# Earlier key path for the next unit in the attention loop: reordered key projection, rotation, variances and key scaling across the tensor, vector and scalar engines

A Trainium2 kernel in raw Bass, reviewed for correctness before it was run.

## The reference

~~~python
import numpy as np
import jax
import jax.numpy as jnp
def _softmax(x, axis=-1):
    return jax.nn.softmax(x, axis=axis)
def _gelu(x):
    return jax.nn.gelu(x, approximate=True)
def _silu(x):
    return jax.nn.silu(x)
def _sigmoid(x):
    return jax.nn.sigmoid(x)
def _layernorm(x, axis=-1, eps=1e-05):
    m = jnp.mean(x, axis=axis, keepdims=True)
    v = jnp.var(x, axis=axis, keepdims=True)
    return (x - m) / jnp.sqrt(v + eps)
def _scatter_add(tgt, idx, src, axis=0):
    return tgt.at[idx].add(src)
def _segment_sum(src, seg, n):
    return jax.ops.segment_sum(src, seg, n)
kernel_name = 'mk_cond_resid_d4_seqx_r8_0f8b9c'
def setup_inputs(seed: int=0):
    np.random.seed(seed)
    _w = jnp.asarray
    def _rec_inputs():
        import jax
        import jax.numpy as jnp
        _rk = jax.random.key(seed)
        x = -0.000125 + 0.9999 * jax.random.normal(jax.random.fold_in(_rk, 1), (8, 128, 512), jnp.float32)
        _lenS = 128 - jax.random.randint(jax.random.fold_in(_rk, 7), (8,), 0, max(1, 128 // 4) + 1, jnp.int32)
        _lenS2 = 128 - jax.random.randint(jax.random.fold_in(_rk, 8), (8,), 0, max(1, 128 // 4) + 1, jnp.int32)
        itok_B_0_23 = jax.random.randint(jax.random.fold_in(_rk, 11), (8,), 0, 24, jnp.int32)
        itok_B_0_15 = jax.random.randint(jax.random.fold_in(_rk, 12), (8,), 0, 16, jnp.int32)
        itok_B_3_7 = jax.random.randint(jax.random.fold_in(_rk, 13), (8,), 3, 8, jnp.int32)
        itok_Bx16_0_63 = jax.random.randint(jax.random.fold_in(_rk, 14), (8, 16), 0, 64, jnp.int32)
        itok_B_207_1644 = jax.random.randint(jax.random.fold_in(_rk, 15), (8,), 207, 1645, jnp.int32)
        return (x, itok_B_0_23, itok_B_0_15, itok_B_3_7, itok_Bx16_0_63, itok_B_207_1644)
    x, itok_B_0_23, itok_B_0_15, itok_B_3_7, itok_Bx16_0_63, itok_B_207_1644 = _rec_inputs()
    def _L0_cond_setup():
        import jax, jax.numpy as jnp
        import numpy as np
        R = 16
        ALPHA = 32
        SCALING = ALPHA / R
        SLOTS = 32
        IN_F = 512
        OUT_F = 512
        B, T = (8, 128)
        key = jax.random.key(seed)
        k1, k2, k3, k4, k5, k6 = jax.random.split(key, 6)
        x = jax.random.normal(k1, (B, T, IN_F), dtype=jnp.float32)
        adapter_mapping = jax.random.randint(k2, (B,), 0, SLOTS, dtype=jnp.int32)
        W = jax.random.normal(k3, (OUT_F, IN_F), dtype=jnp.float32) * 0.02
        b = jax.random.normal(k4, (OUT_F,), dtype=jnp.float32) * 0.02
        lora_As = jax.random.normal(k5, (SLOTS, IN_F, R), dtype=jnp.float32) * 0.02
        lora_Bs = jax.random.normal(k6, (SLOTS, R, OUT_F), dtype=jnp.float32) * 0.02
        return {'x': x, 'adapter_mapping': adapter_mapping, 'W': W, 'b': b, 'lora_As': lora_As, 'lora_Bs': lora_Bs}
    _L0_cond_all = _L0_cond_setup()
    _L0_cond_in = {k: v for k, v in _L0_cond_all.items() if k in ('W', 'b', 'lora_As', 'lora_Bs')}
    del _L0_cond_all
    def _L1_cond_setup():
        import jax, jax.numpy as jnp
        import numpy as np
        MAX_LORAS = 16
        IN, OUT = (512, 512)
        B, S = (8, 256)
        key = jax.random.key(seed)
        k1, k2, k3 = jax.random.split(key, 3)
        x = jax.random.normal(k1, (B, S, IN), dtype=jnp.float32)
        adapter_ids = jax.random.randint(k2, (B,), 0, MAX_LORAS)
        weight = jax.random.normal(k3, (MAX_LORAS, OUT, IN), dtype=jnp.float32) * 0.02
        return {'x': x, 'adapter_ids': adapter_ids, 'weight': weight}
    _L1_cond_all = _L1_cond_setup()
    _L1_cond_in = {k: v for k, v in _L1_cond_all.items() if k in ('weight',)}
    del _L1_cond_all
    def _L2_cond_setup():
        import jax, jax.numpy as jnp
        import numpy as np
        RANK = 16
        ALPHA = 16.0
        SCALING = ALPHA / RANK
        N_ADAPTERS = 8
        IN_F = 512
        OUT_F = 512
        BATCH = 4
        SEQ = 256
        key = jax.random.key(seed)
        kx, ka, kb, ki = jax.random.split(key, 4)
        x = jax.random.normal(kx, (BATCH, SEQ, IN_F), dtype=jnp.float32)
        A = jax.random.normal(ka, (N_ADAPTERS, OUT_F, RANK), dtype=jnp.float32) * 0.02
        B = jax.random.normal(kb, (N_ADAPTERS, RANK, IN_F), dtype=jnp.float32) * 0.02
        adapter_ids = jax.random.randint(ki, (BATCH,), 0, N_ADAPTERS, dtype=jnp.int32)
        return {'x': x, 'A': A, 'B': B, 'adapter_ids': adapter_ids}
    _L2_cond_all = _L2_cond_setup()
    _L2_cond_in = {k: v for k, v in _L2_cond_all.items() if k in ('A', 'B')}
    del _L2_cond_all
    def _L3_cond_setup():
        import jax, jax.numpy as jnp
        import numpy as np
        B, S, HID = (4, 128, 512)
        D, HQ, HK = (128, 32, 8)
        PAGES, PSIZE, NPP = (64, 32, 16)
        THETA = 10000.0
        EPS = 1e-06
        SCALE = 1.0 / float(np.sqrt(D))
        def _rmsnorm(t, w):
            var = jnp.mean(t * t, axis=-1, keepdims=True)
            return t * jax.lax.rsqrt(var + EPS) * w
        def _rope(t, pos):
            inv_freq = 1.0 / THETA ** (jnp.arange(0, D, 2, dtype=jnp.float32) / D)
            freqs = pos[..., None].astype(jnp.float32) * inv_freq
            cos = jnp.cos(freqs)[:, :, None, :]
            sin = jnp.sin(freqs)[:, :, None, :]
            t1, t2 = (t[..., :D // 2], t[..., D // 2:])
            return jnp.concatenate([t1 * cos - t2 * sin, t2 * cos + t1 * sin], axis=-1)
        key = jax.random.key(seed)
        ks = jax.random.split(key, 10)
        x = jax.random.normal(ks[0], (B, S, HID), jnp.float32)
        Wq = jax.random.normal(ks[1], (HQ * D, HID), jnp.float32) * 0.02
        Wk = jax.random.normal(ks[2], (HK * D, HID), jnp.float32) * 0.02
        Wv = jax.random.normal(ks[3], (HK * D, HID), jnp.float32) * 0.02
        Wo = jax.random.normal(ks[4], (HID, HQ * D), jnp.float32) * 0.02
        q_norm_w = jax.random.uniform(ks[5], (D,), jnp.float32)
        k_norm_w = jax.random.uniform(ks[6], (D,), jnp.float32)
        k_cache = jax.random.normal(ks[7], (PAGES, PSIZE, HK, D), jnp.float32)
        v_cache = jax.random.normal(ks[8], (PAGES, PSIZE, HK, D), jnp.float32)
        block_table = jnp.arange(B * NPP, dtype=jnp.int32).reshape(B, NPP)
        cache_seqlens = jax.random.randint(ks[9], (B,), 0, 475).astype(jnp.int32)
        return dict(x=x, Wq=Wq, Wk=Wk, Wv=Wv, Wo=Wo, q_norm_w=q_norm_w, k_norm_w=k_norm_w, k_cache=k_cache, v_cache=v_cache, block_table=block_table, cache_seqlens=cache_seqlens)
    _L3_cond_all = _L3_cond_setup()
    _L3_cond_in = {k: v for k, v in _L3_cond_all.items() if k in ('Wq', 'Wk', 'Wv', 'Wo', 'q_norm_w', 'k_norm_w', 'k_cache', 'v_cache')}
    del _L3_cond_all
    return {'x': x, 'itok_B_0_23': itok_B_0_23, 'itok_B_0_15': itok_B_0_15, 'itok_B_3_7': itok_B_3_7, 'itok_Bx16_0_63': itok_Bx16_0_63, 'itok_B_207_1644': itok_B_207_1644, 'L0_cond_W': _L0_cond_in['W'], 'L0_cond_b': _L0_cond_in['b'], 'L0_cond_lora_As': _L0_cond_in['lora_As'], 'L0_cond_lora_Bs': _L0_cond_in['lora_Bs'], 'L1_cond_weight': _L1_cond_in['weight'], 'L2_cond_A': _L2_cond_in['A'], 'L2_cond_B': _L2_cond_in['B'], 'L3_cond_Wq': _L3_cond_in['Wq'], 'L3_cond_Wk': _L3_cond_in['Wk'], 'L3_cond_Wv': _L3_cond_in['Wv'], 'L3_cond_Wo': _L3_cond_in['Wo'], 'L3_cond_q_norm_w': _L3_cond_in['q_norm_w'], 'L3_cond_k_norm_w': _L3_cond_in['k_norm_w'], 'L3_cond_k_cache': _L3_cond_in['k_cache'], 'L3_cond_v_cache': _L3_cond_in['v_cache']}
def reference(x, itok_B_0_23, itok_B_0_15, itok_B_3_7, itok_Bx16_0_63, itok_B_207_1644, L0_cond_W, L0_cond_b, L0_cond_lora_As, L0_cond_lora_Bs, L1_cond_weight, L2_cond_A, L2_cond_B, L3_cond_Wq, L3_cond_Wk, L3_cond_Wv, L3_cond_Wo, L3_cond_q_norm_w, L3_cond_k_norm_w, L3_cond_k_cache, L3_cond_v_cache):
    import jax
    import jax.numpy as jnp
    def _L0_cond_ref(x, adapter_mapping, W, b, lora_As, lora_Bs):
        import jax, jax.numpy as jnp
        import numpy as np
        R = 16
        ALPHA = 32
        SCALING = ALPHA / R
        SLOTS = 32
        IN_F = 512
        OUT_F = 512
        B, T = (8, 128)
        base_out = jnp.einsum('bti,oi->bto', x, W) + b
        A = lora_As[adapter_mapping]
        Bm = lora_Bs[adapter_mapping]
        lora_h = jnp.einsum('bti,bir->btr', x, A)
        lora_out = jnp.einsum('btr,bro->bto', lora_h, Bm)
        return base_out + lora_out * SCALING
    def _L1_cond_ref(x, adapter_ids, weight):
        import jax, jax.numpy as jnp
        import numpy as np
        MAX_LORAS = 16
        IN, OUT = (512, 512)
        B, S = (8, 256)
        w = weight[adapter_ids]
        return jnp.einsum('bsi,boi->bso', x, w)
    def _L2_cond_ref(x, A, B, adapter_ids):
        import jax, jax.numpy as jnp
        import numpy as np
        RANK = 16
        ALPHA = 16.0
        SCALING = ALPHA / RANK
        N_ADAPTERS = 8
        IN_F = 512
        OUT_F = 512
        BATCH = 4
        SEQ = 256
        B_sel = B[adapter_ids]
        A_sel = A[adapter_ids]
        Bx = jnp.einsum('bni,bri->bnr', x, B_sel)
        out = jnp.einsum('bnr,bor->bno', Bx, A_sel)
        return out * SCALING
    def _L3_cond_ref(x, Wq, Wk, Wv, Wo, q_norm_w, k_norm_w, k_cache, v_cache, block_table, cache_seqlens):
        import jax, jax.numpy as jnp
        import numpy as np
        B, S, HID = (4, 128, 512)
        D, HQ, HK = (128, 32, 8)
        PAGES, PSIZE, NPP = (64, 32, 16)
        THETA = 10000.0
        EPS = 1e-06
        SCALE = 1.0 / float(np.sqrt(D))
        def _rmsnorm(t, w):
            var = jnp.mean(t * t, axis=-1, keepdims=True)
            return t * jax.lax.rsqrt(var + EPS) * w
        def _rope(t, pos):
            inv_freq = 1.0 / THETA ** (jnp.arange(0, D, 2, dtype=jnp.float32) / D)
            freqs = pos[..., None].astype(jnp.float32) * inv_freq
            cos = jnp.cos(freqs)[:, :, None, :]
            sin = jnp.sin(freqs)[:, :, None, :]
            t1, t2 = (t[..., :D // 2], t[..., D // 2:])
            return jnp.concatenate([t1 * cos - t2 * sin, t2 * cos + t1 * sin], axis=-1)
        bsz, seqlen, _ = x.shape
        q = jnp.einsum('bsd,ed->bse', x, Wq).reshape(bsz, seqlen, HQ, D)
        k = jnp.einsum('bsd,ed->bse', x, Wk).reshape(bsz, seqlen, HK, D)
        v = jnp.einsum('bsd,ed->bse', x, Wv).reshape(bsz, seqlen, HK, D)
        q = _rmsnorm(q, q_norm_w)
        k = _rmsnorm(k, k_norm_w)
        pos = cache_seqlens[:, None] + jnp.arange(seqlen)[None, :]
        q = _rope(q, pos)
        k = _rope(k, pos)
        L = NPP * PSIZE
        kc = k_cache[block_table].reshape(bsz, L, HK, D)
        vc = v_cache[block_table].reshape(bsz, L, HK, D)
        k_all = jnp.concatenate([kc, k], axis=1)
        v_all = jnp.concatenate([vc, v], axis=1)
        valid_c = jnp.arange(L)[None, :] < cache_seqlens[:, None]
        valid = jnp.concatenate([valid_c, jnp.ones((bsz, seqlen), dtype=bool)], axis=1)
        rep = HQ // HK
        k_all = jnp.repeat(k_all, rep, axis=2)
        v_all = jnp.repeat(v_all, rep, axis=2)
        scores = jnp.einsum('bqhd,bkhd->bhqk', q, k_all) * SCALE
        scores = jnp.where(valid[:, None, None, :], scores, -1e+30)
        probs = jax.nn.softmax(scores, axis=-1)
        o = jnp.einsum('bhqk,bkhd->bqhd', probs, v_all)
        o = o.reshape(bsz, seqlen, HQ * D)
        return jnp.einsum('bse,de->bsd', o, Wo)
    x = x + _L0_cond_ref(x, itok_B_0_23, L0_cond_W, L0_cond_b, L0_cond_lora_As, L0_cond_lora_Bs)
    x = x + _L1_cond_ref(x, itok_B_0_15, L1_cond_weight)
    x = x + _L2_cond_ref(x, L2_cond_A, L2_cond_B, itok_B_3_7)
    x = x + _L3_cond_ref(x, L3_cond_Wq, L3_cond_Wk, L3_cond_Wv, L3_cond_Wo, L3_cond_q_norm_w, L3_cond_k_norm_w, L3_cond_k_cache, L3_cond_v_cache, itok_Bx16_0_63, itok_B_207_1644)
    return x
_drawn_inputs = setup_inputs
def setup_inputs(seed=0):
    import zlib
    import numpy as np
    out = dict(_drawn_inputs(seed))
    spreads = {}
    factors = {'L0_cond_b': 3.297,
     'L3_cond_Wk': 24.888,
     'L3_cond_Wv': 34.433,
     'L3_cond_q_norm_w': 3.367,
     'L3_cond_k_norm_w': 22.362,
     'L3_cond_k_cache': 8.0,
     'L3_cond_v_cache': 8.0}
    for name, (base, spread) in spreads.items():
        noise = np.random.default_rng([zlib.crc32(name.encode()), seed]).standard_normal(out[name].shape)
        drawn = base * np.exp(spread * noise) if base else spread * noise
        out[name] = jnp.asarray(drawn.astype(out[name].dtype))
    for name, factor in factors.items():
        out[name] = (out[name] * factor).astype(out[name].dtype)
    return out
~~~

## The kernel before

This version passed the check below.

Parts that the change does not touch are left out, as marked.

~~~python
from contextlib import ExitStack
import numpy as np
import concourse.bass as bass
from concourse import mybir
ALU = mybir.AluOpType
ACT = mybir.ActivationFunctionType
F32 = mybir.dt.float32
F32R = mybir.dt.float32r
I32 = mybir.dt.int32
P = 128
B = 8
HID = 512
KT = HID // P
RANK = 16
STACK = 96
HIGH, LOW, AGAIN = 0, 32, 64
SLOTS0, SLOTS1, SLOTS2 = 32, 16, 8
HQ, HK, D = 32, 8, 128
GROUP = HQ // HK
PAGES, PSIZE, NPP = 64, 32, 16
CACHE = NPP * PSIZE
CCH = CACHE // P
CH = CCH + 1
KEYS = CACHE + P
ROWS_PER_PAGE = PSIZE // CCH
UNITS = HK * B
WQKV = GROUP * D + 2 * D
WCOLS = KT * WQKV + GROUP * HID
WCH = WCOLS // B
AHEAD = B + 1
BLOCK = 32
NB = P // BLOCK
THETA = 10000.0
EPS = 1e-06
SCALE = 1.0 / float(np.sqrt(D))
LORA_SCALE = 2.0
NEG = -1e30
TWO_PI = 2.0 * np.pi
TURN_A = 6.28125
TURN_B = float(np.float32(np.round((TWO_PI - TURN_A) * 2.0**21) / 2.0**21))
TURN_C = float(TWO_PI - TURN_A - TURN_B)
ROUND_MAGIC = 1.5 * 2.0**23
PI_BELOW = float(np.nextafter(np.float32(np.pi), np.float32(0.0)))
def build(nc, x, x_t, ids0, ids1, ids2, table, lens, w0_t, bias0, lora_a, lora_b, w1_t, w2_b, w2_a,
          w_qkvo, q_norm, k_norm, k_rows, v_rows, inv_freq, row_in_table, ident_in, out):
    ctx = ExitStack()
    with ctx:
        def sem(name):
            return ctx.enter_context(nc.semaphore(name))
        def sb(name, shape, dt=F32, scope=ctx):
            return scope.enter_context(nc.sbuf_tensor(name, shape, dt))
        def pb(name, shape, scope=ctx):
            return scope.enter_context(nc.psum_tensor(name, shape, F32))
# ... lines 54 to 71 left out
        blocks_dram = nc.dram_tensor("blocks_placed", [2 * NB, BLOCK, NB, CH * 2 * BLOCK], F32).ap()
        xt_dram = nc.dram_tensor("xt_split", [B, P, 2, HID], F32).ap()
# ... lines 74 to 89 left out
        with ExitStack() as p1:
# ... lines 91 to 141 left out
            def psem(name):
                return ctx.enter_context(nc.semaphore(name))
# ... lines 144 to 163 left out
        with ExitStack() as p2:
# ... lines 165 to 195 left out
            def psem(name):
                return ctx.enter_context(nc.semaphore(name))
            mask_set = psem("mask_set")
            q_proj, kv_proj = psem("q_proj"), psem("kv_proj")
            sq_done, var_done, rstd_done, gain_done = (psem(s) for s in ("sq_done", "var_done", "rstd_done", "gain_done"))
            key_rotated = psem("key_rotated")
# ... lines 202 to 212 left out
            MIDDLE = KEYS - (512 - P)
            CUTS = ((KEYS - MIDDLE, KEYS), (0, KEYS - MIDDLE)), ((0, MIDDLE), (MIDDLE, KEYS))
            def keys_of(kt, u, lo, hi):
                return kt[:, bass.ds((u & 1) * KEYS + lo, hi - lo)]
            PAIR = 2 * P
# ... lines 218 to 234 left out
            with nc.Block() as block:
                @block.sync
                def _(sp):
# ... lines 238 to 302 left out
                    def next_input(u):
                        sp.wait_ge(kv_proj, u)
                        sp.nop(nofuse=True)
                        sp.dma_start(x_s[:, :, :].bitcast(F32), xt_dram[bass.ds(u & 7, 1), :, :, :].rearrange("a p s c -> p (a s) c")).then_inc(x_s_in, 16)
# ... lines 307 to 358 left out
                def _(pool):
# ... lines 360 to 458 left out
                    def last_values(u):
# ... lines 460 to 463 left out
                        nc.gpsimd.indirect_dma_start(
                            v_raw[:, :], None, v_rows, bass.IndirectOffsetOnAxis(v_row[:, 0:1], axis=0)).then_inc(v_in, 16)
                    def step(n, weights, keys, last, first=False, second=False):
                        if not first:
                            move_new_value(n - 1, not second)
                            if last:
                                last_values(n)
                            elif not second:
                                next_values(n - 1)
                        if weights:
                            pool.wait_ge(w_rounded, n + AHEAD + 1)
                            weight_low(n + AHEAD, w_raw[:, 0, :]).then_inc(w_split, 1)
                        if not last:
                            sum_queries(n + 1)
                            norm_factors(n + 1)
# ... lines 479 to 494 left out
                def _(act):
# ... lines 496 to 598 left out
                            act.wait_ge(var_done, u)
                        for h in heads:
                            square(ps_q[:, h * D:(h + 1) * D], h)
                    def key_squares(u):
                        act.wait_ge(kv_proj, u + 1)
                        square(ps_kv[:, 0:D], GROUP)
                    def scale_key(u):
                        act.wait_ge(key_summed, u + 1)
                        act.wait_ge(rstd_done, u + 1)
                        nc.scalar.activation(rot[:, GROUP, :], key_sum[:, :], ACT.Copy, scale=rstd[:, GROUP:GROUP + 1]).then_inc(key_scaled, 1)
                    def cached_high(u, first=False, bank=ps_x[:, :]):
                        act.wait_ge(kc_turned, u + 1)
                        if not first:
                            act.wait_ge(scores, GROUP * (u - 1))
                        copy(keys_of(kt_hi, u, 0, CACHE), bank).then_inc(kc_hi_out, 1)
                    def rotated_high(u):
                        act.wait_ge(rot_turned, u + 1)
                        copy(qt_hi[:, :], ps_q[:, :])
                        copy(keys_of(kt_hi, u, CACHE, KEYS), ps_kv[:, 2 * D:3 * D]).then_inc(qt_hi_out, 1)
                    def out_high(u, pair, first=False):
                        act.wait_ge(pv_done, 2 * u + pair + 1)
                        if not first:
                            act.wait_ge(out_proj, u)
                        copy(ot_hi[:, pair * PAIR:(pair + 1) * PAIR], ps_o[pair][:, 0:PAIR]).then_inc(ot_hi_out, 1)
                    def new_value(u, first=False):
                        if not first:
                            act.wait_ge(vn_moved, u - 1)
                        copy(next_value(u), ps_kv[:, D:2 * D]).then_inc(vn_out, 1)
                    def exps(n, h):
                        act.wait_ge(low_done, GROUP * n + h + 1)
                        nc.scalar.activation(prob[:, h, :], prob[:, h, :], ACT.Exp, bias=low[:, h:h + 1], scale=-1.0,
                                             accum_out=total[:, h:h + 1]).then_inc(exp_done, 1)
                    def normalize(n, h):
                        act.wait_ge(inv_done, GROUP * n + h + 1)
                        nc.scalar.activation(prob[:, h, :], prob[:, h, :], ACT.Copy, scale=inv[:, h:h + 1]).then_inc(prob_done, 1)
                    def place_rest(n, first=False):
                        act.wait_ge(blocks_out, 32 * (n + 1))
                        if not first:
                            act.wait_ge(pv_done, 2 * n)
                        for j in range(NB // 2, NB):
                            place_rows(act, j)
                    def keep_turned(pair, i, turned):
                        act.wait_ge(last_turned, turned)
                        copy(last_home(pair, i), last_banks[pair][i]).then_inc(last_kept_act, 1)
                    def step(n, last, head=True, out=True, first=False, third=False):
                        if head:
                            out_high(n - 2, 1, first=first)
                        if out:
                            place_rest(n - 1, first=not head)
                        exps(n, 0)
                        exps(n, 1)
                        normalize(n, 0)
                        normalize(n, 1)
                        if not last:
                            query_squares(n + 1, range(GROUP))
                            key_squares(n + 1)
                            new_value(n + 1, first=not out)
                        if third:
                            third_turned(B - 1)
                            store(B - 1)
                        exps(n, 2)
                        exps(n, 3)
                        if not last:
                            scale_key(n + 1)
                        normalize(n, 2)
                        normalize(n, 3)
                        if not last:
                            cached_high(n + 1, first=not out)
                            rotated_high(n + 1)
                        if last:
                            keep_turned(0, 0, 1)
                            keep_turned(0, 2, 3)
                        if out:
                            out_high(n - 1, 0, first=not head)
                    query_squares(0, range(GROUP), first=True)
                    key_squares(0)
                    new_value(0, first=True)
                    second_low_rank(B - 2)
                    scale_key(0)
                    last_factor_high(B // 2 - 1, 1)
                    cached_high(0, first=True, bank=ps_s[:, 0:512])
                    rotated_high(0)
                    second_turned(B - 1)
                    third_turned(B - 2)
                    second_low_rank(B - 1)
                    store(B - 2)
                    step(0, False, head=False, out=False, third=True)
                    step(1, False, head=False)
                    step(2, False, first=True)
                    with act.Fori(3, UNITS - 1) as n:
                        step(n, False)
                    step(UNITS - 1, True)
                    out_high(UNITS - 2, 1)
                    keep_turned(1, 0, 4)
                    out_high(UNITS - 1, 0)
                    out_high(UNITS - 1, 1)
                @block.tensor
                def _(pe):
                    def turn(dst, src, done):
                        for k in range(KT):
                            mm = nc.tensor.transpose(dst[:, k * P:(k + 1) * P], src[:, k * P:(k + 1) * P], ident[:, :])
                        mm.then_inc(done, 1)
                    def three(dst, lhs, rhs, first, final):
                        (lh, ll), (rh, rl) = lhs, rhs
                        nc.tensor.matmul(dst, lh, rh, start=first, stop=False)
                        nc.tensor.matmul(dst, lh, rl, start=False, stop=False)
                        return nc.tensor.matmul(dst, ll, rh, start=False, stop=final)
                    def base(e, at, first=False, free=None):
                        pe.wait_ge(xt_lo_out, e + 1)
                        if free is not None:
                            pe.wait_ge(x1_out, free)
                        for k in range(KT):
                            if first:
                                pe.wait_ge(w0_lo_out, k + 1)
                            cut = slice(k * P, (k + 1) * P)
                            mm = three(ps_l0[at][:, :], (xbt_hi[:, cut], xbt_lo[:, cut]), (w0_hi[:, k, :], w0_lo[:, k, :]), k == 0, False)
                        mm.then_inc(base_done, 1)
                    def lora_in(i, s):
                        at = slot(s)
                        pe.wait_ge(ab0_in[at], 64 * turns_of_slot(i, s))
                        for k in range(KT):
                            mm = nc.tensor.matmul(ps_h0, a0[:, at, k, :], xbt[:, at, k * P:(k + 1) * P],
                                                  start=(k == 0), stop=(k == KT - 1))
                        mm.then_inc(h0_done, 1)
# ... lines 723 to 783 left out
                    def project_queries(u, first=False):
# ... lines 785 to 788 left out
                        project(ps_q[:, :], u, 0, GROUP * D).then_inc(q_proj, 1)
                    def project_new_key(u, first=False):
                        if not first:
                            pe.wait_ge(vn_out, u)
                        project(ps_kv[:, 0:2 * D], u, GROUP * D, 2 * D).then_inc(kv_proj, 1)
                    def turn_cached(u, bank=ps_x[:, :]):
                        pe.wait_ge(k_in, 16 * (u + 1))
# ... lines 796 to 822 left out
                        pe.wait_ge(vn_moved, u + 1)
                        pe.wait_ge(pt_in, 16 * NB * (u + 1))
                        if not first:
                            pe.wait_ge(ot_lo_out, 2 * u)
                        for pair in (0, 1):
                            if pair == 1 and not first:
                                pe.wait_ge(y_added, u)
                            for c in range(CH):
                                v = v_home[:, c * D:(c + 1) * D] if c < CCH else v_new[:, :]
                                mm = nc.tensor.matmul(ps_o[pair][:, 0:PAIR], v, turned_probs(c, pair),
                                                      start=c == 0, stop=c == CH - 1)
                            mm.then_inc(pv_done, 1)
                    def turn_last(pair):
                        pe.wait_ge(prob_done, GROUP * (UNITS - 1) + 2 * pair + 2)
                        if pair == 1:
                            pe.wait_ge(low_done, GROUP * UNITS)
                        for c in range(CH):
                            bank = last_banks[pair][c // 2]
                            for h in (0, 1):
                                at = (c % 2) * PAIR + h * P
                                mm = nc.tensor.transpose(bank[:, at:at + P], prob[:, 2 * pair + h, c * P:(c + 1) * P], ident[:, :])
                            if c % 2 or c == CH - 1:
                                mm.then_inc(last_turned, 1)
                    def last_values():
                        u = UNITS - 1
                        pe.wait_ge(v_in, 16 * u)
                        pe.wait_ge(vn_moved, u + 1)
                        pe.wait_ge(ot_lo_out, 2 * u)
                        for pair in (0, 1):
                            pe.wait_ge(last_kept_act, 2 + pair)
                            pe.wait_ge(last_kept_dve, 1 + 2 * pair)
                            if pair == 1:
                                pe.wait_ge(y_added, u)
                            for c in range(CH):
                                v = v_raw[:, c * D:(c + 1) * D] if c < CCH else v_new[:, :]
                                at = (pair * CH + c) * PAIR
                                mm = nc.tensor.matmul(ps_o[pair][:, 0:PAIR], v, last_probs[:, at:at + PAIR],
                                                      start=c == 0, stop=c == CH - 1)
                            mm.then_inc(pv_done, 1)
                    def put_last():
                        u = UNITS - 1
                        for h in range(GROUP):
                            pe.wait_ge(ot_lo_out, 2 * u + 1 + h // 2)
                            ot = ot_hi[:, h * P:(h + 1) * P], ot_lo[:, h * P:(h + 1) * P]
                            mm = three(ps_x[:, :], ot, weight_rows(u, KT * WQKV + h * HID, HID), h == 0, h == GROUP - 1)
                        mm.then_inc(out_proj, 1)
                    def put_out(u):
                        pe.wait_ge(ot_lo_out, 2 * u + 2)
                        for h in range(GROUP):
                            ot = ot_hi[:, h * P:(h + 1) * P], ot_lo[:, h * P:(h + 1) * P]
                            mm = three(ps_o1[:, :], ot, weight_rows(u, KT * WQKV + h * HID, HID), h == 0, h == GROUP - 1)
                        mm.then_inc(out_proj, 1)
                    def step(n, last, out=True, pv=True, third=False):
                        pe.wait_ge(qt_lo_out, n + 1)
                        pe.wait_ge(kc_lo_out, n + 1)
                        score_pair(n, 0)
                        if third:
                            layer_2_out(B - 1, slot(B - 1))
                        if not last:
                            project_queries(n + 1)
                        score_pair(n, 1)
                        if third:
                            third_turn(B - 1)
                        if not last:
                            project_new_key(n + 1)
                        if out:
                            put_out(n - 2)
                        if not last:
                            turn_cached(n + 1)
                            turn_rotated(n + 1)
                        if last:
                            turn_last(0)
                        if pv:
                            values(n - 1, first=not out, beside=last)
                    def first_unit():
                        pe.wait_ge(w_split, B)
                        project_queries(0, first=True)
                        project_new_key(0, first=True)
                    base(0, 0, first=True)
                    lora_in(0, 0)
                    lora_out(0, 0)
                    pe.wait_ge(ident_in_place, 16)
                    layers(0, 0, l2=False, t3=False, first=True)
                    layers(0, 1, t3=False)
                    layers(1, 0, third=True)
                    layers(1, 1)
                    with pe.Fori(2, B // 2 - 1) as i:
                        layers(i, 0)
                        layers(i, 1)
                    layers(B // 2 - 1, 0)
                    layers(B // 2 - 1, 1, l0=False, units=first_unit)
                    turn_cached(0, ps_s[:, 0:512])
                    turn_rotated(0)
                    pe.wait_ge(x2_out, B)
                    turn(ps_t2, x2[:, slot(B - 1), :], t2_done)
                    third_turn(B - 2)
                    layer_2_in(B // 2 - 1, 1)
                    step(0, False, out=False, pv=False, third=True)
                    step(1, False, out=False)
                    with pe.Fori(2, UNITS - 1) as n:
                        step(n, False)
                    step(UNITS - 1, True)
                    turn_last(1)
                    put_out(UNITS - 2)
                    last_values()
                    put_last()
                @block.vector
                def _(dve):
                    def rest(dst, src, high):
                        return nc.vector.tensor_tensor(dst, src, high.bitcast(F32), ALU.subtract)
                    def input_low(i, s):
                        dve.wait_ge(xt_hi_out, 2 * i + s + 1)
                        rest(xbt_lo[:, :], xbt[:, slot(s), :], xbt_hi[:, :]).then_inc(xt_lo_out, 1)
                    def third_turned(e):
                        dve.wait_ge(t3_hi, e + 1)
                        rest(x3t[:, 1, :], ps_t3[:, :], x3t[:, 0, :]).then_inc(t3_lo, 1)
                    def first_factor_low(i, s):
                        at = slice(AGAIN, STACK)
                        dve.wait_ge(b0_hi_out, 2 * i + s + 1)
                        rest(b0_split[at, :], b0[at, slot(s), :], b0_split[at, :]).then_inc(b0_lo_out, 1)
                    def last_factor_low(i, s):
                        at = slice(AGAIN, STACK)
                        dve.wait_ge(a2_hi_out, 2 * i + s + 1)
                        rest(a2_split[at, :], a2[at, slot(s), :], a2_split[at, :]).then_inc(a2_lo_out, 1)
                    def lora_low(e):
# ... lines 948 to 991 left out
                        dve.wait_ge(x2_out, t + 1)
                        if l0:
                            first_sum(i, s + 1)
                        if l2:
                            third_sum(t - 1, slot(s - 1), first=second)
                            keep_sum(t - 1)
                    nc.vector.memset(b0[:, :, :], 0.0)
                    nc.vector.memset(a2[:, :, :], 0.0)
                    nc.vector.memset(h0[:, :].bitcast(F32), 0.0)
                    nc.vector.memset(h2[:, :].bitcast(F32), 0.0).then_inc(stacks_set, 1)
                    dve.wait_ge(stacks_set, 1)
                    nc.vector.memset(h0[HIGH:HIGH + RANK + 1, :].bitcast(F32), 1.0)
                    nc.vector.memset(h0[AGAIN:AGAIN + RANK + 1, :].bitcast(F32), 1.0).then_inc(stacks_set, 1)
                    input_low(0, 0)
                    for k in range(KT):
                        dve.wait_ge(w0_hi_out, k + 1)
                        rest(w0_lo[:, k, :], w0_raw[:, k, :], w0_hi[:, k, :]).then_inc(w0_lo_out, 1)
                    first_factor_low(0, 0)
                    lora_low(0)
                    first_sum(0, 0)
                    input_low(0, 1)
                    dve.wait_ge(tables_in, 16 * 6)
                    nc.vector.tensor_scalar(tab8[:, :], tab_i[:, :], float(ROWS_PER_PAGE), None, ALU.mult).then_inc(tab8_set, 1)
                    dve.wait_ge(tab8_set, 1)
                    nc.vector.tensor_tensor(
                        row_id[:, :].rearrange("p (g b) -> p g b", g=HK), part_row[:, :].rearrange("p (g b) -> p g b", g=HK),
                        tab8[:, :].rearrange("p (g b) -> p g b", g=1).broadcast_to([P, HK, B]), ALU.add).then_inc(row_id_set, 1)
                    layers(0, 0, l2=False, t3=False)
                    layers(0, 1, t3=False, second=True)
                    layers(1, 0)
                    layers(1, 1)
                    layers(2, 0)
                    def rest(dst, src, high):
                        return nc.vector.tensor_tensor(dst, src, high.bitcast(F32), ALU.subtract)
                    def set_mask(u):
                        nc.vector.tensor_scalar(mask[:, 0:CACHE], pos[:, :], len_f[:, bass.ds(u & 7, 1)], NEG,
                                                ALU.is_ge, ALU.mult).then_inc(mask_set, 1)
                    def swap(src, heads):
                        return src.rearrange("p (h s d) -> p h s d", h=heads, s=2)
                    def halves(u, table, heads):
                        for o in (0, D // 2):
                            yield slice(o, o + D // 2), slice(D // 2 - o, D - o), table[:, bass.ds(u & 7, 1), o:o + D // 2].broadcast_to([P, heads, D // 2])
                    def rotate_queries(u, first=False):
                        dve.wait_ge(q_proj, u + 1)
                        if not first:
                            dve.wait_ge(q_summed, u)
                        q = ps_q[:, :].rearrange("p (h d) -> p h d", h=GROUP)
                        nc.vector.tensor_tensor(rot_a[:, 0:GROUP, :], q, cos_q[:, bass.ds(u & 7, 1), :].broadcast_to([P, GROUP, D]), ALU.mult)
                    def rotate_queries_rest(u):
                        q = ps_q[:, :].rearrange("p (h d) -> p h d", h=GROUP)
                        for here, there, sines in halves(u, sin_q, GROUP):
                            ins = nc.vector.tensor_tensor(rot_b[:, 0:GROUP, here], q[:, :, there], sines, ALU.mult)
                        ins.then_inc(q_rotated, 1)
                    def variances(u, first=False):
                        dve.wait_ge(sq_done, (GROUP + 1) * (u + 1))
                        dve.wait_ge(vn_out, u + 1)
                        if not first:
                            dve.wait_ge(rstd_done, u)
                        nc.vector.tensor_scalar(var[:, :], sq[:, :], 1.0 / D, EPS, ALU.mult, ALU.add).then_inc(var_done, 1)
                    def rotate_key(u, first=False):
                        if not first:
                            dve.wait_ge(key_scaled, u)
                        key = ps_kv[:, 0:D].rearrange("p (h d) -> p h d", h=1)
                        nc.vector.tensor_tensor(rot_a[:, GROUP:, :], key, cos_k[:, bass.ds(u & 7, 1), :], ALU.mult)
                        for here, there, sines in halves(u, sin_k, 1):
                            ins = nc.vector.tensor_tensor(rot_b[:, GROUP:, here], key[:, :, there], sines, ALU.mult)
                        ins.then_inc(key_rotated, 1)
                        dve.wait_ge(key_rotated, u + 1)
                        nc.vector.tensor_tensor(key_sum[:, :], rot_a[:, GROUP, :], rot_b[:, GROUP, :], ALU.add).then_inc(key_summed, 1)
                    def gains(u, first=False):
                        dve.wait_ge(rstd_done, u + 1)
                        nc.vector.tensor_scalar(q_gain[:, :], rstd[:, 0:GROUP], -SCALE, None, ALU.mult).then_inc(gain_done, 1)
                    def weights_high(n):
                        dve.wait_ge(w_raw_in, 16 * (n + 1))
                        weight_high(nc.vector.tensor_copy, n + AHEAD, w_raw[:, 0, :]).then_inc(w_rounded, 1)
                    def cached_low(u, bank=ps_x[:, :]):
                        dve.wait_ge(kc_hi_out, u + 1)
                        rest(keys_of(kt_lo, u, 0, CACHE), bank, keys_of(kt_hi, u, 0, CACHE)).then_inc(kc_lo_out, 1)
                    def rotated_low(u):
                        dve.wait_ge(qt_hi_out, u + 1)
                        rest(qt_lo[:, :], ps_q[:, :], qt_hi[:, :])
                        rest(keys_of(kt_lo, u, CACHE, KEYS), ps_kv[:, 2 * D:3 * D], keys_of(kt_hi, u, CACHE, KEYS)).then_inc(qt_lo_out, 1)
                    def out_low(u, pair):
                        dve.wait_ge(ot_hi_out, 2 * u + pair + 1)
                        half = slice(pair * PAIR, (pair + 1) * PAIR)
                        rest(ot_lo[:, half], ps_o[pair][:, 0:PAIR], ot_hi[:, half]).then_inc(ot_lo_out, 1)
                    def lowest(n, h):
                        dve.wait_ge(scores, GROUP * n + h + 1)
                        dve.nop(nofuse=True)
                        nc.vector.tensor_tensor_reduce(
                            out=prob[:, h, :], in0=ps_s[:, score_slot(h):score_slot(h) + KEYS], in1=mask[:, :], scale=q_gain[:, h:h + 1], scalar=3.0e38,
                            op0=ALU.add, op1=ALU.min, accum_out=low[:, h:h + 1]).then_inc(low_done, 1)
                    def inverse(n, h):
                        dve.wait_ge(exp_done, GROUP * n + h + 1)
                        nc.vector.reciprocal(inv[:, h:h + 1], total[:, h:h + 1]).then_inc(inv_done, 1)
                    def keep_turned(pair, i, turned):
                        dve.wait_ge(last_turned, turned)
                        dve.wait_ge(blocks_out, 32 * (UNITS - 1))
                        nc.vector.tensor_copy(last_home(pair, i), last_banks[pair][i]).then_inc(last_kept_dve, 1)
                    def add_out(u, bank=ps_o1):
                        dve.wait_ge(out_proj, u + 1)
                        yb = y[:, bass.ds(u & 7, 1), :].rearrange("p a c -> p (a c)")
                        nc.vector.tensor_tensor(yb, bank[:, :], yb, ALU.add).then_inc(y_added, 1)
                    def turn_blocks(n, h, first=False):
                        dve.wait_ge(prob_done, GROUP * n + h + 1)
                        if h == 0 and not first:
                            dve.wait_ge(blocks_out, 32 * n)
                        nc.vector.transpose(blocks[:, h // 2, :, :, h % 2, :].rearrange("p j c q -> p c j q"),
                                            prob[:, h, :].rearrange("p (c j k) -> p c j k", c=CH, j=NB)).then_inc(blocks_turned, 1)
                    def step(n, weights, last, head=True, out=True, first=False):
                        if head:
                            out_low(n - 2, 1)
                        dve.wait_ge(mask_set, n + 1)
                        dve.wait_ge(gain_done, n + 1)
                        if not first:
                            dve.wait_ge(blocks_turned, GROUP * n)
                        lowest(n, 0)
                        lowest(n, 1)
                        if weights:
                            weights_high(n)
                        inverse(n, 0)
                        inverse(n, 1)
                        if not last:
                            rotate_queries(n + 1)
                            rotate_queries_rest(n + 1)
                        if first:
                            third_sum(B - 1, slot(B - 1))
                            keep_sum(B - 1)
                        lowest(n, 2)
                        lowest(n, 3)
                        if first:
                            third_turned(B - 1)
                        if not last:
                            turn_blocks(n, 0, first)
                            variances(n + 1)
                            rotate_key(n + 1)
                            turn_blocks(n, 1)
                        inverse(n, 2)
                        inverse(n, 3)
                        if head:
                            add_out(n - 2)
                        if last:
                            keep_turned(0, 1, 2)
                        else:
                            turn_blocks(n, 2)
                            turn_blocks(n, 3)
                            cached_low(n + 1)
                            rotated_low(n + 1)
                            gains(n + 1)
                        if out:
                            out_low(n - 1, 0)
                        if not last:
                            dve.wait_ge(low_done, GROUP * (n + 1))
                            set_mask(n + 1)
                    def query_tables():
                        dve.wait_ge(trig_done, 1)
                        rotary_tables(wq_row, wq_signed, cos_q, sin_q)
                    def key_tables():
                        rotary_tables(wk_row, wk_signed, cos_k, sin_k)
                    query_tables()
                    layers(2, 1)
                    key_tables()
                    layers(B // 2 - 1, 0, input_next=False)
                    third_turned(B - 3)
                    last_factor_low(B // 2 - 1, 0)
                    dve.wait_ge(tables_set, 2)
                    rotate_queries(0, first=True)
                    rotate_queries_rest(0)
                    variances(0, first=True)
                    rotate_key(0, first=True)
                    second_low_rank_low(B - 2)
                    gains(0)
                    second_sum(B - 1, slot(B - 1))
                    cached_low(0, ps_s[:, 0:512])
                    dve.wait_ge(x2_out, B)
                    third_sum(B - 2, slot(B - 2))
                    keep_sum(B - 2)
                    rotated_low(0)
                    third_turned(B - 2)
                    last_factor_low(B // 2 - 1, 1)
                    second_low_rank_low(B - 1)
                    dve.wait_ge(h2_lo_out, B)
                    nc.vector.memset(mask[:, CACHE:], 0.0)
                    set_mask(0)
                    step(0, True, False, head=False, out=False, first=True)
                    step(1, True, False, head=False)
                    with dve.Fori(2, UNITS - AHEAD) as n:
                        step(n, True, False)
                    with dve.Fori(UNITS - AHEAD, UNITS - 1) as n:
                        step(n, False, False)
                    step(UNITS - 1, False, True)
                    out_low(UNITS - 2, 1)
                    keep_turned(1, 1, 5)
                    keep_turned(1, 2, 6)
                    add_out(UNITS - 2)
                    out_low(UNITS - 1, 0)
                    out_low(UNITS - 1, 1)
                    add_out(UNITS - 1, ps_x)
def kernel(x, itok_B_0_23, itok_B_0_15, itok_B_3_7, itok_Bx16_0_63, itok_B_207_1644, L0_cond_W, L0_cond_b,
# ... lines 1191 to 1239 left out
    for name, a in arrays.items():
        a = np.ascontiguousarray(a)
        sent[f"{name}_dram"] = a
        args.append(nc.dram_tensor(f"{name}_dram", a.shape, mybir.dt.from_np(a.dtype), kind="ExternalInput").ap())
    args.append(nc.dram_tensor("out_dram", (B, P, HID), F32, kind="ExternalOutput").ap())
# ... lines 1245 to 1248 left out
~~~

## The change

The change starts the next unit's key work inside the current unit, before the second pair of heads is scored. The tensor engine projects key and value right after the queries. The vector engine turns the first head's blocks, rotates the key and forms the variances before `lowest(n, 2)`, and the scalar engine scales the key before `exps(n, 2)`. `rotate_key` gains its own wait on `kv_proj`, so the rotation no longer has to sit behind the variances and can overlap the scalar engine's squares.

~~~diff
--- before.py
+++ after.py
@@ -655,12 +655,12 @@
                             new_value(n + 1, first=not out)
                         if third:
                             third_turned(B - 1)
                             store(B - 1)
+                        if not last:
+                            scale_key(n + 1)
                         exps(n, 2)
                         exps(n, 3)
-                        if not last:
-                            scale_key(n + 1)
                         normalize(n, 2)
                         normalize(n, 3)
                         if not last:
                             cached_high(n + 1, first=not out)
@@ -879,13 +879,13 @@
                         if third:
                             layer_2_out(B - 1, slot(B - 1))
                         if not last:
                             project_queries(n + 1)
+                        if not last:
+                            project_new_key(n + 1)
                         score_pair(n, 1)
                         if third:
                             third_turn(B - 1)
-                        if not last:
-                            project_new_key(n + 1)
                         if out:
                             put_out(n - 2)
                         if not last:
                             turn_cached(n + 1)
@@ -1048,8 +1048,9 @@
                         if not first:
                             dve.wait_ge(rstd_done, u)
                         nc.vector.tensor_scalar(var[:, :], sq[:, :], 1.0 / D, EPS, ALU.mult, ALU.add).then_inc(var_done, 1)
                     def rotate_key(u, first=False):
+                        dve.wait_ge(kv_proj, u + 1)
                         if not first:
                             dve.wait_ge(key_scaled, u)
                         key = ps_kv[:, 0:D].rearrange("p (h d) -> p h d", h=1)
                         nc.vector.tensor_tensor(rot_a[:, GROUP:, :], key, cos_k[:, bass.ds(u & 7, 1), :], ALU.mult)
@@ -1116,16 +1117,17 @@
                             rotate_queries_rest(n + 1)
                         if first:
                             third_sum(B - 1, slot(B - 1))
                             keep_sum(B - 1)
+                        if not last:
+                            turn_blocks(n, 0, first)
+                            rotate_key(n + 1)
+                            variances(n + 1)
                         lowest(n, 2)
                         lowest(n, 3)
                         if first:
                             third_turned(B - 1)
                         if not last:
-                            turn_blocks(n, 0, first)
-                            variances(n + 1)
-                            rotate_key(n + 1)
                             turn_blocks(n, 1)
                         inverse(n, 2)
                         inverse(n, 3)
                         if head:
~~~

## The check

The check is the build for the chip, then a run in the instruction-level simulator with its race detector on. The run must end, and the outputs must be finite and agree with the reference within bounds. The ways it can end:

A. it passes
B. a data race: two accesses to the same memory (SBUF, PSUM or DRAM) that nothing orders, a PSUM bank conflict among them
C. a semaphore race: a wait that different increments can meet, or an increment or clear that is not ordered with a wait and can change what the wait sees
D. deadlock or hang: instructions wait on each other for ever, whether the build finds the cycle, the simulator stops, or the run times out
E. NaN or inf turns up in an output or on the way
F. wrong values: finite, but they differ from the reference by more than the check allows
G. a read of memory that was never written or still holds another tile's data, or an access out of bounds
H. the build refuses the kernel: no space, an operand or instruction that the hardware rules do not allow, or a check of the builder such as low-precision accumulation
I. the chip stops the program with an error

## The review, before the run

**Least trusted: the bank of `ps_kv`, read by ACT and DVE.**

For unit u = n+1, `project(ps_kv[:, 0:2 * D], ...)` raises `kv_proj` to n+2. Three instruction groups then read the projected columns in this bank:
- ACT `key_squares`: `square(ps_kv[:, 0:D], GROUP)`, after `kv_proj >= n+2`.
- ACT `new_value`: `copy(next_value(u), ps_kv[:, D:2 * D])`, which raises `vn_out` to n+2.
- DVE `rotate_key`: one multiply with `cos_k` and two with `sin_k`, all reading `ps_kv[:, 0:D]`.

For a unit's key and value, `ps_kv` uses 3·128 fp32 columns, which lie in one 2 KiB bank, and every access covers all four quadrants.

Before the change, `variances` ran first on DVE. It waits on `sq_done` for `(GROUP + 1) * (u + 1)` and on `dve.wait_ge(vn_out, u + 1)`. The variance needs only `sq`; it has no use for `vn_out`. That wait makes DVE enter the bank only after ACT's last read of the projected columns.

After the change, `rotate_key(n + 1)` precedes `variances(n + 1)`. Its waits are `kv_proj >= n+2` and `key_scaled >= n+1`. The second concerns the previous unit's `scale_key`, which ACT issues one step earlier. `turn_blocks(n, 0)` just before it waits on `prob_done >= 4n+1`, which ACT raises before `query_squares(n + 1)`. None of these shows that `key_squares(n + 1)` or `new_value(n + 1)` has finished.

In the other direction, ACT waits for `key_summed` only in `scale_key`, after both of its reads. The two engines are therefore released by the same `kv_proj` value and may be in the bank together. This holds for every n from 0 to UNITS-2. Unit 0 is prepared before the loop, where `variances(0)` still precedes `rotate_key(0)`.

The Trainium skill's "PSUM — Partial Sum Buffer" counts ScalarE read against VectorE read in one bank and quadrant as a collision, even on disjoint columns. The added `kv_proj` wait covers only the read after write.

**Other points checked**

- PE write into `ps_kv`: safe. Step n starts with `qt_lo_out >= n+1`, so `rotated_high(n)`, `rotated_low(n)` and the earlier `rotate_key(n)` are over. `vn_out >= n+1` covers `new_value(n)`.
- `turn_rotated(n + 1)` into `ps_kv[:, 2 * D:3 * D]`: its source row comes from `scale_key`, which follows ACT's reads and, through `key_summed`, DVE's.
- `rot[:, GROUP, :]`: `scale_key(n + 1)` overwrites it after ACT's own `rot_turned` wait for unit n.
- `key_sum`: protected by `key_scaled >= n+1`.
- `var`: protected by `rstd_done >= n+1`. `rstd` is rewritten only after `var_done >= n+2`, by which time `scale_key(n)` and `gains(n)` have run.
- `score_pair(n, 1)`: it needs the score slots released by `lowest(n, 0)` and `lowest(n, 1)`. Both precede every new wait on DVE, so there is no cycle.
- ACT `exps(n, 2)` now sits behind `rstd_done >= n+2`. The chain is Pool, `var_done`, `sq_done` and `vn_out`, then ACT work already issued. It never returns to `exps(n, 2)` in the visible code.
- First step: `third_turned(B - 1)` on ACT needs PE's `third_turn`, which follows `score_pair(0, 1)`; that needs only `lowest(0, 0)` and `lowest(0, 1)`. `store` can be served after DVE's `lowest(0, 3)`.
- `turn_blocks(n, 0)`: still waits on `blocks_out >= 32n`. The order of `blocks_turned` increments is unchanged.
- Counts: one `kv_proj`, `key_summed`, `key_scaled` and `var_done` per unit, as before.
- `x_s`: `next_input` still waits on `kv_proj`, raised after both projections.
- Arithmetic, shapes and dtypes are unchanged.

The remaining doubt is whether the detector reports two reads of a bank. The old `vn_out` wait, which has no data purpose in `variances`, suggests that it does.

Chances: A 0.18, B 0.72, C 0.01, D 0.05, E 0.005, F 0.02, G 0.005, H 0.005, I 0.005.

Forecast: B.

## The result

The version failed with a data race.

~~~text
PsumBankConflict: PSUM bank conflict (core 0): DVE READ(ps_kv) and the earlier Activation READ(ps_kv) both use PSUM bank 6, partitions 0-31, and nothing orders them: the earlier instruction is Activation instruction #114 and engine DVE is only synchronized with Activation instructions through #107. Two engines may not access one 2048-byte PSUM bank within the same 32-partition quadrant at the same time, reads included and whether or not their bytes overlap (here partitions 0-127 on Activation and 0-127 on DVE): the bank is one single-ported RAM per partition and the hardware does not arbitrate. On trn2 the NEFF runs to completion and NRT reports TRAINIUM_NC_ERROR_TYPE_PSUM_COLLISION (NRT_EXEC_COMPLETED_WITH_ERR, code 1004), a colliding read can return corrupted data and a colliding Activation or DVE write is mostly dropped; measured for every pairing of a PE write, an Activation read or write and a DVE read or write in one block, clean across quadrants and across banks. Order the two with a semaphore wait, or put them on different banks. (neuron-cc's scheduler fences such pairs, in a pass concourse does not run; Tile serializes the accesses to each PSUM bank.)
Prior Instruction I-1364 : ACT Activation out=[dt.float32@v_next_set+128:[[256, 128], [1, 128]]] in=[dt.float32@ps_kv_set+128:[[512, 128], [1, 128]], 0, 1, 0] func=ActivationFunctionType.Copy  update:S[vn_out]++1
Current Instruction I-2880 : DVE TensorTensor wait:S[key_scaled]>=1 out=[dt.float32@rot_a_set+512:[[640, 128], [1, 128]]] in=[dt.float32@ps_kv_set:[[512, 128], [1, 128]], dt.float32@cos_k_set+128:[[1024, 128], [1, 128]]] op=AluOpType.mult 
~~~

## The repair

A later version passed the same check. Against the failing version:

~~~diff
--- before.py
+++ after.py
@@ -1043,19 +1043,18 @@
                             ins = nc.vector.tensor_tensor(rot_b[:, 0:GROUP, here], q[:, :, there], sines, ALU.mult)
                         ins.then_inc(q_rotated, 1)
                     def variances(u, first=False):
                         dve.wait_ge(sq_done, (GROUP + 1) * (u + 1))
                         dve.wait_ge(vn_out, u + 1)
                         if not first:
                             dve.wait_ge(rstd_done, u)
                         nc.vector.tensor_scalar(var[:, :], sq[:, :], 1.0 / D, EPS, ALU.mult, ALU.add).then_inc(var_done, 1)
                     def rotate_key(u, first=False):
-                        dve.wait_ge(kv_proj, u + 1)
                         if not first:
                             dve.wait_ge(key_scaled, u)
                         key = ps_kv[:, 0:D].rearrange("p (h d) -> p h d", h=1)
                         nc.vector.tensor_tensor(rot_a[:, GROUP:, :], key, cos_k[:, bass.ds(u & 7, 1), :], ALU.mult)
                         for here, there, sines in halves(u, sin_k, 1):
                             ins = nc.vector.tensor_tensor(rot_b[:, GROUP:, here], key[:, :, there], sines, ALU.mult)
                         ins.then_inc(key_rotated, 1)
                         dve.wait_ge(key_rotated, u + 1)
                         nc.vector.tensor_tensor(key_sum[:, :], rot_a[:, GROUP, :], rot_b[:, GROUP, :], ALU.add).then_inc(key_summed, 1)
@@ -1114,20 +1113,20 @@
                         inverse(n, 1)
                         if not last:
                             rotate_queries(n + 1)
                             rotate_queries_rest(n + 1)
                         if first:
                             third_sum(B - 1, slot(B - 1))
                             keep_sum(B - 1)
                         if not last:
                             turn_blocks(n, 0, first)
+                            variances(n + 1)
                             rotate_key(n + 1)
-                            variances(n + 1)
                         lowest(n, 2)
                         lowest(n, 3)
                         if first:
                             third_turned(B - 1)
                         if not last:
                             turn_blocks(n, 1)
                         inverse(n, 2)
                         inverse(n, 3)
                         if head:
~~~

## Which parts matter

Each of these was run through the same check:

- only the part of the repair at lines 1052 to 1052 (from `dve.wait_ge(kv_proj, u + 1)`) of the failing version: failed with a data race ("PsumBankConflict: PSUM bank conflict (core 0): DVE READ(ps_kv) and the earlier PE WRITE(ps_kv) both use PSUM bank 6, partitions 0-31, and nothing orders them: the earlier instruction is PE instruction #369 and engine DVE is only synchronized with PE instructions through #357. Two engines may not access one 2048-byte PSUM bank within the same 32-partition quadrant at the same time, reads included and whether or not their bytes overlap (here partitions 0-127 on PE and 0-127 on DVE): the bank is one single-ported RAM per partition and the hardware does not ")
- only the part of the repair at lines 1123 to 1124 (from `rotate_key(n + 1)`) of the failing version: passed the check

## Why

The fault is the new order in `step` on the vector engine, where `rotate_key(n + 1)` now comes before `variances(n + 1)`.

The tool names two reads of bank 6.
- The earlier is an Activation copy of 128 columns from `ps_kv_set+128` with `update:S[vn_out]++1`. That is `copy(next_value(u), ps_kv[:, D:2 * D]).then_inc(vn_out, 1)` in `new_value`.
- The later is a vector multiply of `ps_kv_set` with `cos_k_set+128` into `rot_a_set+512`. That is the first multiply of `rotate_key`.

The unit can be counted. `cos_k` is indexed by `bass.ds(u & 7, 1)` with 128 columns per entry, so the offset 128 is entry 1. The instruction also carries `wait:S[key_scaled]>=1`, and `rotate_key` waits for `key_scaled` at `u`. It is therefore `rotate_key(1)`, reached from `step(0, ...)`.

The gap in the message can be counted too. Before `rotate_key(1)` the vector engine runs `turn_blocks(0, 0, first)`, which waits for `prob_done` at 1, raised by `normalize(0, 0)`. After that, ACT issues `normalize(0, 1)`, four query squares, one key square and the copy of `new_value(1)`, seven instructions in all. From #107 that ends at #114, the numbers in the message. The count takes one instruction per square and gives waits no number of their own; `square` is left out, but `(GROUP + 1) * (u + 1)` increments of `sq_done` fit it.

The other waits do not close the gap. `kv_proj` is raised by the tensor engine and releases both readers alike. `key_scaled` at 1 belongs to unit 0. ACT waits for `key_summed` only in `scale_key`, after the key square and the copy have read the bank.

In the version that passed, the order came from `variances`, which ran first with `dve.wait_ge(sq_done, (GROUP + 1) * (u + 1))` and `dve.wait_ge(vn_out, u + 1)`. The second has no use in the variance itself. It held the rotation out of the bank until ACT's key square and copy had read it.

The swap in `step` is the repair: run alone on the failing version, it passed. It is a cure, because real semaphore waits again order both ACT reads before the rotation.

Dropping `dve.wait_ge(kv_proj, u + 1)` is not part of the cure. Alone it failed, this time against the tensor engine's write of `ps_kv`, since nothing then ordered even the projection before the rotation. With `variances` first the wait is redundant: `key_squares` waits for `kv_proj` before it raises `sq_done`. The full repair, which lacks the wait, passed.

The earlier `project_new_key`, `scale_key` and `turn_blocks(n, 0, first)` stay in the repaired version, so they were not at fault.

Two things are not settled. The tool shows one pair; the key square is as unordered as the copy by the same reasoning, but no message names it. Replacing the `kv_proj` wait by the waits for `sq_done` and `vn_out` inside `rotate_key`, with the failing order kept, was not run.

## On a chip

Yes, if the two reads overlap in time: by the Trainium skill's "PSUM — Partial Sum Buffer", a ScalarE read beside a VectorE read in one bank and quadrant raised the collision error on trn2, and the colliding readers mostly got wrong data. Nothing shown measures whether these two reads would overlap in this kernel's timing, but no semaphore keeps them apart.

## The review in hindsight

The review was right. The deciding step was to ask what order `variances` had been giving to `rotate_key`: "The variance needs only `sq`; it has no use for `vn_out`." A wait without a data purpose in its own function may be protecting something after it; here it was, and the swap moved the protected read ahead of it.

It then listed what the vector engine had observed at the new place: `kv_proj`, the previous unit's `key_scaled`, and `prob_done` from `turn_blocks(n, 0)`, "which ACT raises before `query_squares(n + 1)`". The message's #107 and #114 agree with that list.

It also said that the added wait "covers only the read after write". The run without that wait, with the failing order kept, reported just that: a conflict with the tensor engine's write. The doubt left at the end, whether two reads of one bank are reported, is answered by the message. No real flaw shows in the step that decided it.

## What to carry to other kernels

When two calls on one engine change places, list the waits inside the call that used to come first: later calls may depend on them, even when the wait has no data use where it stands. For a PSUM bank, ask of every pair of engines what orders them, reads against reads included and disjoint columns included. A wait for the producer orders each reader after the write, but it releases all readers together and does not order them with each other.
